# A change to a kernel

A Trainium2 kernel in raw Bass. Each change is traced through the code before it is run; then its result is given, and at the end why.

## The kernel

This version passes the check below. Parts that the changes do not touch are left out, as marked.

~~~python
from contextlib import ExitStack
import concourse.bass as bass
from concourse import mybir
ALU = mybir.AluOpType
ACT = mybir.ActivationFunctionType
F32 = mybir.dt.float32
F32R = mybir.dt.float32r
BF16 = mybir.dt.bfloat16
I32 = mybir.dt.int32
AX = mybir.AxisListType
P = 128
EPS = 1e-5
BIG = 1000000.0
ROUND = 12582912.0
def passed(eng, sem):
    eng.sem_inc(sem)
def split_dma(eng, out, in_, parts, sem):
    even = parts // 16 * 16
    eng.dma_start(out[0:even], in_[0:even]).then_inc(sem, 16)
    eng.dma_start(out[even:parts], in_[even:parts]).then_inc(sem, 16)
def over_tiles(eng, step, n):
    step(0, 0, 0, False)
# ... lines 23 to 27 left out
def gps_layer(nc, x, src, dst, gnn_w, attn_l, attn_r, wq, wkv, wproj, bproj,
              gate_w, gate_b, w1, b1, w2, b2, out):
    N, D = x.shape
    H, DH = attn_l.shape
    E, _, F = w1.shape
    QH = 8
    QD = D // QH
    KC = D // P
    T, J = 125, 4
    TS = T * J
    NS = N // TS
    assert NS * TS == N and NS % 2 == 1
    CAP = -(-5 * N // (4 * E))
    T3 = 124
    TS3 = T3 * J
    ST = -(-CAP // TS3)
    ROWS = ST * TS3
    NF = F // P
    HW = DH + E
    TW = H * HW + H
    XW = TW + H + E
    MW = D + E
    GW = D + 2
    table = nc.dram_tensor("graph_table", [N, TW], F32, kind="Internal").ap()
    table_l = nc.dram_tensor("alpha_l_table", [N, H], F32, kind="Internal").ap()
    NB = E * ROWS // T3
    base = ExitStack()
    def sb_in(stack, name, shape, dt=F32):
        return stack.enter_context(nc.sbuf_tensor(name, shape, dt))
    def ps_in(stack, name, shape):
        return stack.enter_context(nc.psum_tensor(name, shape, F32))
    def sem_in(stack, name):
        return stack.enter_context(nc.semaphore(name))
    def tok(t, s, w):
        return t[bass.ds(s * TS, TS), :].rearrange("(p j) w -> p j w", j=J)
    def wide(a, n):
        dims = list(a.shape)
# ... lines 65 to 67 left out
    with base:
# ... lines 69 to 78 left out
        row_at = sb("row_at", [T3, NB], I32)
# ... lines 80 to 93 left out
        ones_b = sb("ones_b", [T, T], BF16)
        base_b = sb("base_b", [1, J * E], BF16)
        prob = sb("prob", [T3, NB])
        s_pool_passed = sem_in(base, "s_pool_passed")
        s_dve_passed = sem_in(base, "s_dve_passed")
        s_act_passed = sem_in(base, "s_act_passed")
        late = ExitStack()
        q_all = sb_in(late, "q_all", [P, KC, N])
        with ExitStack() as ph, nc.Block() as block:
            def sb1(name, shape, dt=F32):
                return sb_in(ph, name, shape, dt)
            wqkvp = q_all[:, 0, N - 4 * KC * D:N].rearrange("p (n c i) -> p n c i", n=4, c=KC)
            attn_bc = q_all[:, 1, N - 2 * D:N].rearrange("p (n i) -> p n i", n=2)
# ... lines 107 to 147 left out
            s_w_in = sem_in(ph, "s_w_in")
# ... lines 149 to 187 left out
            def _(sp):
                def load_x(s, par):
                    split_dma(sp, x_sb[:, par, :, 0:D], tok(x, s, D), T, x_in[par])
                load_x(0, 0)
                for n, w in enumerate((wq, wkv[0:D, :], wkv[D:2 * D, :], wproj)):
                    sp.dma_start(wqkvp[:, n, :, :], w.rearrange("(c p) i -> p c i", p=P)).then_inc(s_w_in, 16)
                sp.dma_start(wg_raw, gnn_w.rearrange("(c p) o -> p c o", p=P)).then_inc(s_w_in, 16)
                sp.dma_start(gate_in, gate_w.rearrange("(c p) e -> p c e", p=P)).then_inc(s_w_in, 16)
                for n, a in enumerate((attn_r, attn_l)):
                    sp.dma_start(attn_bc[:, n, :], a.rearrange("(a h) d -> a (h d)", a=1).partition_broadcast(P))\
                      .then_inc(s_w_in, 16)
                load_x(1, 1)
                for n, idx in enumerate((src, dst)):
                    sp.dma_start(idx_all[:, :, n, :], idx[0:N].rearrange("(s p j) -> p s j", p=T, j=J))\
                      .then_inc(s_later_in, 16)
                sp.dma_start(gate_bc[:, :], gate_b.rearrange("(a e) -> a e", a=1).partition_broadcast(T))\
                  .then_inc(s_later_in, 16)
                sp.dma_start(b_row[:, :], bproj.rearrange("(a n) -> a n", a=1)).then_inc(s_later_in, 16)
                for par in range(2):
                    for j in range(J):
                        sp.dma_start(x_sb[T:T + 1, par, j, 0:D], bproj.rearrange("(a n) -> a n", a=1)).then_inc(s_later_in, 16)
                def step(s, par, h, last, load):
                    if load:
                        sp.wait_ge(s_xn_ready, s + 1)
                        load_x(s + 2, par)
                    sp.wait_ge(s_tab_ready, J * (s + 1))
                    split_dma(sp, tok(table, s, TW), tab_sb[:, par, :, 0:TW], T, tab_out[par])
                    sp.dma_start(tok(table_l, s, H), tab_sb[:, par, :, TW:TW + H]).then_inc(tab_out[par], 16)
                step(0, 0, 0, False, True)
                step(1, 1, 0, False, True)
                with sp.Fori(1, (NS - 3) // 2) as i:
                    step(2 * i, 0, i, False, True)
                    step(2 * i + 1, 1, i, False, True)
                step(NS - 3, 0, (NS - 3) // 2, False, True)
                step(NS - 2, 1, 0, False, False)
                step(NS - 1, 0, 0, True, False)
                sp.wait_ge(tab_out[0], 48 * (NS // 2 + 1))
                sp.wait_ge(tab_out[1], 48 * (NS // 2))
                sp.wait_ge(s_later_in, 16 * (4 + 2 * J))
# ... lines 227 to 289 left out
            def _(act):
                def xn_high(s, par):
                    act.wait_ge(s_xn_ready, s + 1)
                    act.activation(xn_hi[:, par, :, 0:D], xn[:, :, :], ACT.Copy).then_inc(s_xnhi_ready, 1)
                act.wait_ge(s_const1, 1)
                xn_high(0, 0)
                for n, o in enumerate((wq_hi, wk_hi, wv_t, wp_t)):
                    act.wait_ge(s_w_t, n + 1)
                    act.activation(o[:, :, 0:D], psR[n][:, :].rearrange("p (c o) -> p c o", c=KC), ACT.Copy)\
                       .then_inc(s_wsplit, 1)
                act.wait_ge(s_prep_mm, 1)
                act.activation(wg_t, psG[1][:, :].rearrange("p (c o) -> p c o", c=KC), ACT.Copy).then_inc(s_wgt, 1)
                act.wait_ge(s_wa, 4)
                act.wait_ge(s_prep, 6)
                act.activation(wx_hi[:, :, :], wx_f[:, :, :], ACT.Copy).then_inc(s_wsplit, 1)
                def step(s, par, h, last):
                    act.wait_ge(s_t_done, s + 1)
                    for c in range(KC):
                        act.activation(xt_hi[:, c, :], psT[c][:, 0:TS], ACT.Copy).then_inc(s_hit_done, 1)
                    for c in range(KC):
                        act.wait_ge(s_q_mm, KC * s + c + 1)
                        act.wait_ge(s_q_done, KC * s)
                        act.activation(eq[:, c, :], psR[c][:, 0:TS], ACT.Exp).then_inc(s_eq_exp, 1)
                    for n in range(2):
                        act.wait_ge(s_k_mm, 2 * s + n + 1)
                        act.wait_ge(s_k_done, 2 * s)
                        act.activation(ek[:, n, :, :], psR[2 + n][0:T, :].rearrange("p (j o) -> p j o", j=2),
                                       ACT.Exp).then_inc(s_ek_exp, 1)
                    for n in range(2):
                        act.wait_ge(s_k_done, 2 * s + n + 1)
                        act.wait_ge(s_g_done, s)
                        act.activation(k_hi[:, 2 * n:2 * n + 2, :], kf[:, n, :, :], ACT.Copy).then_inc(s_khi_done, 1)
                    if not last:
                        act.wait_ge(s_g_done, s)
                        xn_high(s + 1, 1 - par)
                    for j in range(J):
                        act.wait_ge(s_xt_mm, J * s + j + 1)
                        if j == 0:
                            act.wait_ge(tab_out[par], 48 * h)
                            if not (isinstance(s, int) and s < 2):
                                act.wait_ge(s_xl_done, s - 1)
                        act.activation(tab_sb[:, par, j, :], psR[j][0:T, 0:XW], ACT.Copy).then_inc(s_tab_ready, 1)
                over_tiles(act, step, NS)
# ... lines 333 to 549 left out
        with ExitStack() as ph, nc.Block() as block:
            def sb2(name, shape, dt=F32):
                return sb_in(ph, name, shape, dt)
            HJ = J * QH
# ... lines 554 to 622 left out
            s_q_cur = sem_in(ph, "s_q_cur")
# ... lines 624 to 629 left out
            s_qp_done = sem_in(ph, "s_qp_done")
# ... lines 631 to 651 left out
            NATT, NPR, NLG, NROUTE, NPLACE, NAWAY = 7, 3, 3, 11, 4, 9
            def over_steps(eng, step):
                step(0, 0, 0, 2)
                step(1, 1, 0, 2)
                with eng.Fori(1, (NS - 3) // 2) as i:
                    step(2 * i, 0, i, 2)
                    step(2 * i + 1, 1, i, 2)
                step(NS - 3, 0, (NS - 3) // 2, 2)
                step(NS - 2, 1, (NS - 3) // 2, 1)
                step(NS - 1, 0, NS // 2, 0)
            @block.sync
            def _(sp):
                def load(s, par):
                    split_dma(sp, x_sb[:, par, :, 0:D], tok(x, s, D), T, x_in[par])
                load(0, 0)
                load(1, 1)
                def step(s, par, h, ahead):
                    sp.wait_ge(s_x2_ready, 2 * (s + 1))
                    split_dma(sp, tok(out, s, D), xd[:, par, :, :], T, x_out[par])
                    if ahead == 2:
                        sp.wait_ge(s_mix_mm, 2 * (s + 1))
                        load(s + 2, par)
                over_steps(sp, step)
                for par in range(2):
                    sp.wait_ge(x_out[par], 32 * (NS // 2 + (1 - par)))
            @block.gpsimd
            def _(pool):
                def idx_of(s, par, n):
                    pool.wait_ge(gat[par], 32 * J * n)
                    nc.gpsimd.tensor_copy(idx[:, par, :, :], idx_all[:, bass.ds(s, 1), :, :].rearrange("p a n j -> p (a n) j"))\
                      .then_inc(s_idx, 1)
                def gather(s, par):
                    pool.wait_ge(s_idx, s + 1)
                    passed(pool, s_pool_passed)
                    for n, (to, of) in enumerate(((gl, table_l), (gx, table))):
                        for j in range(J):
                            pool.indirect_dma_start(out=to[:, par, j, :], out_offset=None, in_=of,
                                                    in_offset=bass.IndirectOffsetOnAxis(ap=idx[:, par, n, j:j + 1], axis=0))\
                                .then_inc(gat[par], 16)
                def xl_of(s, par):
                    pool.wait_ge(s_mix_mm, 2 * (s - 1))
                    nc.gpsimd.tensor_copy(x_sb[0:T, par, :, D:MW],
                                          xl_all[:, bass.ds(s, 1), :, :].rearrange("p a j e -> p (a j) e")).then_inc(s_xl, 1)
                def token_of(s):
                    pool.wait_ge(s_at_ready, 3 * J * s)
                    passed(pool, s_pool_passed)
                    nc.gpsimd.tensor_scalar(tokn[:, :], tokn[:, :], float(TS), None, ALU.add).then_inc(s_token, 1)
                    nc.gpsimd.tensor_scalar(ntokn[:, :], ntokn[:, :], float(TS), None, ALU.subtract).then_inc(s_token, 1)
                idx_of(0, 0, 0)
                idx_of(1, 1, 0)
                gather(0, 0)
                gather(1, 1)
                idx_of(2, 0, 1)
                pool.wait_ge(s_bg_done, 2)
                for s in range(2):
                    nc.gpsimd.tensor_copy(x_sb[0:T, s, :, D:MW], xl_all[:, s, :, :]).then_inc(s_xl, 1)
                def step(s, par, h, ahead):
                    if ahead == 2:
                        pool.wait_ge(s_pr, NPR * s + 1)
                        gather(s + 2, par)
                        if not (isinstance(s, int) and s + 3 >= NS):
                            idx_of(s + 3, 1 - par, h + par + 1)
                        xl_of(s + 2, par)
                    token_of(s)
                over_steps(pool, step)
            @block.scalar
            def _(act):
                for c in range(KC):
                    act.wait_ge(s_gt_mm, KC)
                    act.activation(gt_sb[:, c, :], psB[c][:, 0:D], ACT.Copy).then_inc(s_gt_sb_done, 1)
                def inverse_t(s):
                    act.wait_ge(s_inv_mm, s + 1)
                    act.wait_ge(s_b_mm, KC * s)
                    act.activation(inv_t[:, :], inv_at, ACT.Copy).then_inc(s_inv_t, 1)
                def q_copy(s):
                    act.wait_ge(s_d_mm, s)
                    act.activation(q_cur[:, :, :], q_all[:, :, bass.ds(s * TS, TS)], ACT.Copy).then_inc(s_q_cur, 1)
                q_copy(0)
                q_copy(1)
                inverse_t(0)
                for c in range(KC):
                    act.wait_ge(s_mixw_mm, KC)
                    act.activation(mix_w[:, c, :], psM[:, KC + c, 0:MW], ACT.Copy).then_inc(s_mixw_set, 1)
                def att_exp(s):
                    act.wait_ge(s_att, NATT * s + 4)
                    act.activation(att2[:, :, :], att2[:, :, :], ACT.Exp).then_inc(s_att_exp, 1)
                def root(s):
                    act.wait_ge(s_aggr2, J * (s + 1))
                    act.wait_ge(s_rstd2, s)
                    act.activation(std[:, :], mv[:, :, 1], ACT.Sqrt, bias=eps2[:, :]).then_inc(s_std2, 1)
                def logit_exp(s):
                    act.wait_ge(s_route, NROUTE * s + 3)
                    act.activation(lex[:, :, :], lex[:, :, :], ACT.Exp).then_inc(s_l_exp, 1)
                def one_hots(s):
                    act.wait_ge(s_place, NPLACE * (s + 1))
                    act.wait_ge(s_perm_mm, s)
                    act.wait_ge(s_at_ready, 3 * J * s)
                    act.activation(nprb[:, :], prb[:, :], ACT.Copy, scale=-1.0).then_inc(s_away, 1)
                    passed(act, s_act_passed)
                    for j in range(J):
                        act.activation(away[:, j, 0:T3], upto[:, 0:T3], ACT.Abs, bias=row[:, j:j + 1], scale=-1.0)\
                           .then_inc(s_away, 1)
                    for j in range(J):
                        act.activation(away[:, j, T3:T3 + NB], upto[:, T3:T3 + NB], ACT.Abs, bias=blk[:, j:j + 1],
                                       scale=-1.0).then_inc(s_away, 1)
                    act.wait_ge(s_away, NAWAY * (s + 1))
                    act.wait_ge(s_token, 2 * (s + 1))
                    passed(act, s_act_passed)
                    for j in range(J):
                        act.activation(at_row[:, j, :], away[:, j, 0:T3], ACT.Relu, bias=1.0, scale=-1.0)\
                           .then_inc(s_at_ready, 1)
                        for n, (v, nv) in enumerate(((tokn, ntokn), (prb, nprb))):
                            act.activation(at_block[:, j, n, :], away[:, j, T3:T3 + NB], ACT.Relu, bias=v[:, j:j + 1],
                                           scale=nv[:, j:j + 1]).then_inc(s_at_ready, 1)
                def step(s, par, h, ahead):
                    root(s)
                    if ahead > 0:
                        inverse_t(s + 1)
                    logit_exp(s)
                    if ahead > 0:
                        att_exp(s + 1)
                    if ahead > 1:
                        q_copy(s + 2)
                    one_hots(s)
                att_exp(0)
                over_steps(act, step)
            @block.vector
            def _(dve):
# ... lines 780 to 800 left out
                def q_scaled(s):
                    dve.wait_ge(s_mix_mm, 2 * s)
                    for c in range(KC):
                        dve.wait_ge(s_b_mm, KC * s + c + 1)
                        nc.vector.tensor_tensor(qp[:, c, :], psB[c][:, 0:TS], q_all[:, c, bass.ds(s * TS, TS)], ALU.mult)\
                          .then_inc(s_qp_done, 1)
                def att_scores(s, par, n):
                    dve.wait_ge(gat[par], 32 * J * n)
# ... lines 809 to 813 left out
                    dve.wait_ge(s_att, NATT * s + 2)
                    nc.vector.tensor_reduce(atm[:, :], att2[:, :, :], axis=AX.X, op=ALU.max).then_inc(s_att, 1)
                    dve.wait_ge(s_att, NATT * s + 3)
                    nc.vector.tensor_tensor(att2[:, :, :], att2[:, :, :], wide(atm[:, :], H), ALU.subtract)\
# ... lines 818 to 932 left out
            def _(pe):
# ... lines 934 to 975 left out
                def den_spread(s):
                    pe.wait_ge(s_inv_t, s + 1)
                    pe.wait_ge(s_qp_done, KC * s)
                    for c in range(KC):
                        for j in range(J):
# ... lines 981 to 991 left out
                def mix(s):
                    pe.wait_ge(s_qp_done, KC * (s + 1))
                    for j in range(J):
                        for kc in range(KC):
                            ins = nc.tensor.matmul(psM[0:T, j, 0:MW], qp[:, kc, j * T:(j + 1) * T], mix_w[:, kc, :],
                                                   start=False, stop=kc == KC - 1)
                        if j % 2:
                            ins.then_inc(s_mix_mm, 1)
                def positions(s, ahead):
                    pe.wait_ge(s_route, NROUTE * s + 7)
                    pe.wait_ge(s_inv_t, s + 2 if ahead > 0 else NS)
                    nc.tensor.matmul(pos_at, ones_b[0:1, :], base_b[0:1, :], start=True, stop=False)
                    for k in range(1, J):
# ... lines 1005 to 1011 left out
                def listed(s, last):
                    pe.wait_ge(s_at_ready, 3 * J * (s + 1))
                    for j in range(J):
                        ins = nc.tensor.matmul(psP[0:T3, 0:2 * NB], at_row[:, j, :],
                                               at_block[:, j, :, :].rearrange("p n b -> p (n b)"),
                                               start=isinstance(s, int) and s == 0 and j == 0, stop=last and j == J - 1)
                    ins.then_inc(s_perm_mm, 1)
                def step(s, par, h, ahead):
                    if not (isinstance(s, int) and s == 0):
                        listed(s - 1, False)
# ... lines 1022 to 1033 left out
                q_ksum(1)
                x_part(0, 0, 1)
                mix(0)
                pe.wait_ge(s_bg_done, 2)
                over_steps(pe, step)
                listed(NS - 1, True)
        late.close()
        late.close()
        with ExitStack() as ph, nc.Block() as block:
            def sb3(name, shape, dt=F32):
                return sb_in(ph, name, shape, dt)
            NG = E * ST
            wraw = sb3("wraw", [P, KC * F + NF * D])
            w1_raw = wraw[:, 0:KC * F].rearrange("p (c f) -> p c f", c=KC)
            w2_raw = wraw[:, KC * F:].rearrange("p (c d) -> p c d", c=NF)
            w1_hi = sb3("w1_hi", [P, KC, F], F32R)
            w1_lo = sb3("w1_lo", [P, KC, F], F32R)
            w2_hi = sb3("w2_hi", [P, NF, D], F32R)
            w2_lo = sb3("w2_lo", [P, NF, D], F32R)
            b1_rows = sb3("b1_rows", [E * NF, P])
            b1_sb = sb3("b1_sb", [P, E * NF])
            b2_bc = sb3("b2_bc", [T3, E, D])
            xr = sb3("xr", [T3, ST, J, D])
            st6 = sb3("st6c", [T3, J, 6])
            mv = sb3("mvc", [T3, J, 2])
            std = sb3("std", [T3, J])
            rstd = sb3("rstdc", [T3, J])
            nmr = sb3("nmrc", [T3, J])
            eps_c = sb3("eps_c", [P, 1])
            xn3 = sb3("xn3", [T3, J, D])
            xt_hi = sb3("xt3_hi", [P, 2, KC, TS3], F32R)
            xt_lo = sb3("xt3_lo", [P, 2, KC, TS3], F32R)
            hf = sb3("hf", [P, 4, TS3])
            h_hi = sb3("h_hi", [P, 4, TS3], F32R)
            h_lo = sb3("h_lo", [P, 4, TS3], F32R)
            yb = sb3("yb", [T3, J, D])
            ys = sb3("ys", [T3, J, D])
            top = sb3("top", [T3, J, D])
            bottom = sb3("bottom", [T3, J, D])
            yc = sb3("yc", [T3, J, D])
            fin = sb3("fin", [T3, J, D], I32)
            o_sb = sb3("o_sb", [T3, 2, J, D])
            from_i = sb3("from_i", [T3, ST, J], I32)
            to_i = sb3("to_i", [T3, 2, J], I32)
            psX = [ps_in(ph, f"psX3{c}", [P, 512]) for c in range(KC)]
            psH = [ps_in(ph, f"psH{c}", [P, 512]) for c in range(2)]
            psY = [[ps_in(ph, f"psY{p}{c}", [P, 512]) for c in range(J // 2)] for p in range(2)]
            s_b_in = sem_in(ph, "s_b_in")
            s_b2_in = sem_in(ph, "s_b2_in")
            s_w_in = sem_in(ph, "s_w_in")
            s_w1hi = sem_in(ph, "s_w1hi")
            s_w1lo = sem_in(ph, "s_w1lo")
            s_w2hi = sem_in(ph, "s_w2hi")
            s_w2lo = sem_in(ph, "s_w2lo")
            s_xr_in0 = sem_in(ph, "s_xr_in0")
# ... lines 1089 to 1106 left out
            s_ys_done = sem_in(ph, "s_ys_done")
            s_limits_done = sem_in(ph, "s_limits_done")
            s_fin_done = sem_in(ph, "s_fin_done")
            s_yz_done = sem_in(ph, "s_yz_done")
            s_yp_done = sem_in(ph, "s_yp_done")
            s_o_ready = sem_in(ph, "s_o_ready")
            s_xr_clear = sem_in(ph, "s_xr_clear")
            s_from = sem_in(ph, "s_from")
            s_to = sem_in(ph, "s_to")
            s_sc0 = sem_in(ph, "s_sc0")
            s_sc1 = sem_in(ph, "s_sc1")
            s_eps_set = sem_in(ph, "s_eps_set")
            s_b1_t = sem_in(ph, "s_b1_t")
            s_b1_set = sem_in(ph, "s_b1_set")
            xr_in, sc = [s_xr_in0, s_xr_in1, s_xr_in2, s_xr_in3], [s_sc0, s_sc1]
            LAG = 3
            def over_experts(eng, body):
                body(0, False)
                with eng.Fori(1, E - 1) as e:
                    body(e, False)
                body(E - 1, True)
            def is_first(e, st):
                return isinstance(e, int) and e == 0 and st == 0
            @block.sync
            def _(sp):
                def load_w(e):
                    w1e = w1[bass.ds(e, 1), :, :].rearrange("a (c p) f -> p (a c) f", p=P)
                    w2e = w2[bass.ds(e, 1), :, :].rearrange("a (c p) d -> p (a c) d", p=P)
                    sp.dma_start(w1_raw, w1e).then_inc(s_w_in, 16)
                    sp.dma_start(w2_raw, w2e).then_inc(s_w_in, 16)
                sp.dma_start(b1_rows[:, :], b1.rearrange("e (c p) -> (e c) p", p=P)).then_inc(s_b_in, 16)
                load_w(0)
                sp.dma_start(b2_bc[:, :, :], b2.rearrange("(a e) d -> a (e d)", a=1).partition_broadcast(T3)
                             ).then_inc(s_b2_in, 16)
                def body(e, last):
                    for st in range(ST):
                        if st == 1 and not last:
                            for sem in (s_w1hi, s_w1lo, s_w2hi, s_w2lo):
                                sp.wait_ge(sem, NF * (e + 1))
                            load_w(e + 1)
                over_experts(sp, body)
                sp.wait_ge(sc[0], 16 * J * (NG // 2))
                sp.wait_ge(sc[1], 16 * J * (NG // 2))
            @block.gpsimd
            def _(pool):
                def gather(g, slot):
                    if not isinstance(g, int) or g >= ST:
                        pool.wait_ge(s_o_ready, g - ST + 1)
                    else:
                        pool.wait_ge(s_xr_clear, g + 1)
                    nc.gpsimd.tensor_copy(from_i[:, slot, :], row_at[:, bass.ds(J * g, J)]).then_inc(s_from, 1)
                    pool.wait_ge(s_from, g + 1)
                    passed(pool, s_pool_passed)
                    for j in range(J):
                        pool.indirect_dma_start(out=xr[:, slot, j, :], out_offset=None, in_=out,
                                                in_offset=bass.IndirectOffsetOnAxis(ap=from_i[:, slot, j:j + 1], axis=0),
                                                bounds_check=N - 1, oob_is_err=False).then_inc(xr_in[slot], 16)
                def scatter(n, par, used):
                    pool.wait_ge(sc[par], 16 * J * used)
                    nc.gpsimd.tensor_copy(to_i[:, par, :], row_at[:, bass.ds(J * (n - 1), J)]).then_inc(s_to, 1)
                    pool.wait_ge(s_to, n)
                    pool.wait_ge(s_o_ready, n)
                    passed(pool, s_pool_passed)
                    for j in range(J):
                        pool.indirect_dma_start(out=out, in_=o_sb[:, par, j, :], in_offset=None,
                                                out_offset=bass.IndirectOffsetOnAxis(ap=to_i[:, par, j:j + 1], axis=0),
                                                bounds_check=N - 1, oob_is_err=False).then_inc(sc[par], 16)
                for g in range(ST):
                    gather(g, g)
                def body(e, last):
                    for st in range(ST):
                        if not is_first(e, st):
                            scatter(ST * e + st, 1 - st % 2, e * (ST // 2) + (st - 1) // 2)
                            if not (last and st > 0):
                                gather(ST * e + st + ST - 1, (st - 1) % ST)
                over_experts(pool, body)
                scatter(NG, 1, NG // 2 - 1)
            @block.scalar
            def _(act):
                def split_w1(f, n):
                    act.wait_ge(s_w_in, 32 * n)
                    act.activation(w1_hi[:, :, f * P:(f + 1) * P], w1_raw[:, :, f * P:(f + 1) * P], ACT.Copy)\
                       .then_inc(s_w1hi, 1)
                def split_w2(f, n):
                    act.wait_ge(s_w_in, 32 * n)
                    act.activation(w2_hi[:, f, :], w2_raw[:, f, :], ACT.Copy).then_inc(s_w2hi, 1)
                def root(g):
                    act.wait_ge(s_aggr, J * (g + 1))
                    act.wait_ge(s_rstd_ready, g)
                    act.activation(std[:, :], mv[:, :, 1], ACT.Sqrt, bias=eps_c[0:T3, :]).then_inc(s_std_ready, 1)
                def normal(g, slot):
                    act.wait_ge(s_nmr_ready, g + 1)
                    act.wait_ge(s_t_done, g)
                    for j in range(J):
                        ins = act.activation(xn3[:, j, :], xr[:, slot, j, :], ACT.Identity, bias=nmr[:, j:j + 1],
                                             scale=rstd[:, j:j + 1])
                    ins.then_inc(s_xn_ready, 1)
                def high_t(g, par):
                    act.wait_ge(s_t_done, g + 1)
                    for c in range(KC):
                        act.activation(xt_hi[:, par, c, :], psX[c][:, 0:TS3], ACT.Copy).then_inc(s_hit, 1)
                act.wait_ge(s_eps_set, 1)
                root(0)
                normal(0, 0)
                high_t(0, 0)
                act.wait_ge(s_b1_t, 1)
                act.activation(b1_sb[:, :], psY[0][0][:, 0:E * NF], ACT.Copy).then_inc(s_b1_set, 1)
                act.wait_ge(s_b1_set, 1)
                for f in range(NF):
                    split_w1(f, 1)
                def times_prob(n, pair):
                    if pair == 0:
                        act.wait_ge(s_yp_done, n - 1)
                        act.wait_ge(s_limits_done, 2 * (n - 1))
                        act.wait_ge(s_fin_done, n - 1)
                    act.wait_ge(s_yb_done, 2 * (n - 1) + pair + 1)
                    for j in range(2 * pair, 2 * pair + 2):
                        ins = act.activation(ys[:, j, :], yb[:, j, :], ACT.Copy, scale=prob[:, bass.ds(J * (n - 1) + j, 1)])
                    ins.then_inc(s_ys_done, 1)
                def body(e, last):
                    for st in range(ST):
                        g, par = ST * e + st, st % 2
                        end = last and st == ST - 1
                        for f in range(NF):
                            act.wait_ge(s_h_mm, NF * g + f + 1)
                            if not (is_first(e, st) and f < 4):
                                act.wait_ge(s_hlo_ready, NF * g + f - 3)
                                act.wait_ge(s_w2_mm, NF * g + f - 3)
                            passed(act, s_act_passed)
                            act.activation(h_hi[:, f % 4, :], psH[f % 2][:, 0:TS3], ACT.Relu,
                                           bias=b1_sb[:, bass.ds(e * NF + f, 1)]).then_inc(s_hhi_ready, 1)
                            act.activation(hf[:, f % 4, :], psH[f % 2][:, 0:TS3], ACT.Relu,
                                           bias=b1_sb[:, bass.ds(e * NF + f, 1)]).then_inc(s_hf_ready, 1)
                            if is_first(e, st):
                                split_w2(f, 1)
                            if f == 1 and not end:
                                root(g + 1)
                            if f in (2, 3) and not is_first(e, st):
                                times_prob(g, f - 2)
                            if f == 4 and not end:
                                normal(g + 1, (st + 1) % ST)
                            if f == 6 and not end:
                                high_t(g + 1, 1 - par)
                            if st == ST - 1 and not last:
                                split_w1(f, e + 2)
                                if f >= LAG:
                                    act.wait_ge(s_w2_mm, NF * g + f - LAG + 1)
                                    split_w2(f - LAG, e + 2)
                            if st == 0 and f < LAG and not is_first(e, 0):
                                act.wait_ge(s_w2_mm, NF * g - LAG + f + 1)
                                split_w2(NF - LAG + f, e + 1)
                over_experts(act, body)
                for pair in range(2):
                    times_prob(NG, pair)
            @block.vector
            def _(dve):
                for g in range(ST):
                    nc.vector.memset(xr[:, g, :, :], 0.0).then_inc(s_xr_clear, 1)
                nc.vector.memset(eps_c[:, :], EPS).then_inc(s_eps_set, 1)
                def split_w1(f, n):
                    dve.wait_ge(s_w1hi, NF * (n - 1) + f + 1)
                    nc.vector.tensor_tensor(w1_lo[:, :, f * P:(f + 1) * P], w1_raw[:, :, f * P:(f + 1) * P],
                                            w1_hi[:, :, f * P:(f + 1) * P].bitcast(F32), ALU.subtract).then_inc(s_w1lo, 1)
                def split_w2(f, n):
                    dve.wait_ge(s_w2hi, NF * (n - 1) + f + 1)
                    nc.vector.tensor_tensor(w2_lo[:, f, :], w2_raw[:, f, :], w2_hi[:, f, :].bitcast(F32),
                                            ALU.subtract).then_inc(s_w2lo, 1)
                def stats(g, slot, n):
                    dve.wait_ge(xr_in[slot], 16 * J * n)
                    for j in range(J):
                        nc.vector.bn_stats(st6[:, j, :], xr[:, slot, j, :]).then_inc(s_stats, 1)
                    dve.wait_ge(s_xn_ready, g)
                    dve.wait_ge(s_stats, J * (g + 1))
# ... lines 1280 to 1282 left out
                def scales(g):
                    dve.wait_ge(s_std_ready, g + 1)
                    nc.vector.reciprocal(rstd[:, :], std[:, :]).then_inc(s_rstd_ready, 1)
                    dve.wait_ge(s_rstd_ready, g + 1)
                    nc.vector.scalar_tensor_tensor(nmr[:, :], mv[:, :, 0], -1.0, rstd[:, :], ALU.mult, ALU.mult)\
                      .then_inc(s_nmr_ready, 1)
                def low_t(g, par):
                    for c in range(KC):
                        dve.wait_ge(s_hit, KC * g + c + 1)
                        nc.vector.tensor_tensor(xt_lo[:, par, c, :], psX[c][:, 0:TS3], xt_hi[:, par, c, :].bitcast(F32),
                                                ALU.subtract).then_inc(s_lot, 1)
                stats(0, 0, 1)
                scales(0)
                low_t(0, 0)
                for f in range(NF):
                    split_w1(f, 1)
                dve.wait_ge(s_b2_in, 16)
                dve.wait_ge(s_b1_set, 1)
                def limits(n):
                    dve.wait_ge(s_ys_done, 2 * n)
                    nc.vector.tensor_scalar(top[:, :, :], ys[:, :, :], 1e4, 1e4, ALU.is_ge, ALU.mult)\
                      .then_inc(s_limits_done, 1)
                    nc.vector.tensor_scalar(bottom[:, :, :], ys[:, :, :], -1e4, 1e4, ALU.is_le, ALU.mult)\
                      .then_inc(s_limits_done, 1)
                def finite(n):
# ... lines 1308 to 1310 left out
                    dve.wait_ge(s_o_ready, n - 1)
                    nc.vector.tensor_tensor(yc[:, :, :], top[:, :, :], bottom[:, :, :], ALU.subtract).then_inc(s_yz_done, 1)
                def keep_finite(n):
                    dve.wait_ge(s_yz_done, n)
                    dve.wait_ge(s_fin_done, n)
                    passed(dve, s_dve_passed)
                    nc.vector.copy_predicated(yc[:, :, :], fin[:, :, :], ys[:, :, :]).then_inc(s_yp_done, 1)
                def sums(n, par, slot, used):
                    dve.wait_ge(sc[par], 16 * J * used)
                    dve.wait_ge(s_yp_done, n)
                    nc.vector.tensor_tensor(o_sb[:, par, :, :], yc[:, :, :], xr[:, slot, :, :], ALU.add)\
# ... lines 1322 to 1330 left out
                def body(e, last):
                    for st in range(ST):
                        g, par = ST * e + st, st % 2
                        end = last and st == ST - 1
                        after = not is_first(e, st)
                        for f in range(NF):
                            if f == 2 and after:
                                with_bias(g, 1 - par, e if st else e - 1)
                            dve.wait_ge(s_hhi_ready, NF * g + f + 1)
                            dve.wait_ge(s_hf_ready, NF * g + f + 1)
                            if not (is_first(e, st) and f < 4):
                                dve.wait_ge(s_w2_mm, NF * g + f - 3)
                            nc.vector.tensor_tensor(h_lo[:, f % 4, :], hf[:, f % 4, :], h_hi[:, f % 4, :].bitcast(F32),
                                                    ALU.subtract).then_inc(s_hlo_ready, 1)
                            if is_first(e, st):
                                split_w2(f, 1)
                            if f == 0 and not end:
                                stats(g + 1, (st + 1) % ST, e + 1 + (st + 1) // ST)
                            if f == 1 and not end:
                                scales(g + 1)
                            if f == 4 and after:
                                limits(g)
                            if f == 5 and after:
                                finite(g)
                            if f == 6 and not end:
                                low_t(g + 1, 1 - par)
                            if f == 6 and after:
                                keep_finite(g)
                            if f == 7 and after:
                                sums(g, 1 - par, (st - 1) % ST, e * (ST // 2) + (st - 1) // 2)
                            if st == ST - 1 and not last:
                                split_w1(f, e + 2)
                                if f >= LAG:
                                    split_w2(f - LAG, e + 2)
                            if st == 0 and f < LAG and not is_first(e, 0):
                                split_w2(NF - LAG + f, e + 1)
# ... lines 1367 to 1373 left out
            def _(pe):
                def transposes(g):
                    pe.wait_ge(s_xn_ready, g + 1)
                    pe.wait_ge(s_hit, KC * g)
                    pe.wait_ge(s_lot, KC * g)
                    for c in range(KC):
                        for j in range(J):
                            ins = nc.tensor.transpose(psX[c][:, j * T3:(j + 1) * T3], xn3[:, j, c * P:(c + 1) * P],
                                                      ident[0:T3, 0:T3])
                    ins.then_inc(s_t_done, 1)
                pe.wait_ge(s_b_in, 16)
                nc.tensor.transpose(psY[0][0][:, 0:E * NF], b1_rows[:, :], ident[0:E * NF, 0:E * NF]).then_inc(s_b1_t, 1)
                transposes(0)
                pe.wait_ge(s_b1_set, 1)
                def second(e, st, f):
                    g, par = ST * e + st, st % 2
                    if f == 0 and not (isinstance(e, int) and e == 0 and st < 2):
                        pe.wait_ge(s_yb_done, 2 * (g - 1))
                    if st == 0:
                        pe.wait_ge(s_w2hi, NF * e + f + 1)
                        pe.wait_ge(s_w2lo, NF * e + f + 1)
                    pe.wait_ge(s_hhi_ready, NF * g + f + 1)
                    pe.wait_ge(s_hlo_ready, NF * g + f + 1)
                    for j in range(J):
                        for n, (hh, w) in enumerate(((h_hi, w2_hi), (h_hi, w2_lo), (h_lo, w2_hi))):
                            ins = nc.tensor.matmul(psY[par][j // 2][0:T3, (j % 2) * D:(j % 2 + 1) * D],
                                                   hh[:, f % 4, j * T3:(j + 1) * T3], w[:, f, :],
                                                   start=f == 0 and n == 0 and j % 2 == 0,
                                                   stop=f == NF - 1 and n == 2 and j % 2 == 1)
                    ins.then_inc(s_w2_mm, 1)
                def body(e, last):
                    for st in range(ST):
                        g, par = ST * e + st, st % 2
                        for f in range(NF):
                            if f == 0:
                                pe.wait_ge(s_hit, KC * (g + 1))
                                pe.wait_ge(s_lot, KC * (g + 1))
                            if st == 0:
                                pe.wait_ge(s_w1hi, NF * e + f + 1)
                                pe.wait_ge(s_w1lo, NF * e + f + 1)
                            if not (is_first(e, st) and f < 2):
                                pe.wait_ge(s_hf_ready, NF * g + f - 1)
                                pe.wait_ge(s_hhi_ready, NF * g + f - 1)
                            n = 0
                            for w, xt in ((w1_hi, xt_hi), (w1_lo, xt_hi), (w1_hi, xt_lo)):
                                for kc in range(KC):
                                    ins = nc.tensor.matmul(psH[f % 2][:, 0:TS3], w[:, kc, f * P:(f + 1) * P],
                                                           xt[:, par, kc, :], start=n == 0, stop=n == 3 * KC - 1)
                                    n += 1
                            ins.then_inc(s_h_mm, 1)
                            if f == 6 and not (last and st == ST - 1):
                                transposes(g + 1)
                            if f >= 2:
                                second(e, st, f - 2)
                            elif not is_first(e, st):
                                second(e if st else e - 1, (st - 1) % ST, NF + f - 2)
                over_experts(pe, body)
                for f in range(NF - 2, NF):
                    second(E - 1, ST - 1, f)
_INS = ["x", "src", "dst", "L0_gnn_weight", "L0_gnn_attn_l", "L0_gnn_attn_r", "L0_mix_Wq", "L0_mix_Wkv",
        "L0_mix_Wproj", "L0_mix_bproj", "L0_ffn_gate_w", "L0_ffn_gate_b", "L0_ffn_w1", "L0_ffn_b1",
        "L0_ffn_w2", "L0_ffn_b2"]
def kernel(**inputs):
    import numpy as _np
    import concourse.bacc as _bacc
    from concourse import mybir as _mybir
# ... lines 1440 to 1442 left out
    for name in _INS:
        a = _np.ascontiguousarray(inputs[name])
        arrays[f"in_{name}"] = a
        args.append(nc.dram_tensor(f"in_{name}", a.shape, _mybir.dt.from_np(a.dtype), kind="ExternalInput").ap())
    out = nc.dram_tensor("out_0", arrays["in_x"].shape, _mybir.dt.float32, kind="ExternalOutput").ap()
# ... lines 1448 to 1451 left out
~~~

## The check

Each version is built for the chip and then run in the instruction-level simulator with its race detector on. The run must end, and the outputs must be finite and agree with the reference within bounds. A version can fail by a data race, a semaphore race, a deadlock, NaN or inf, wrong values, a read of memory that it has not written, or a refusal by the build. The simulator fills memory that was never written with NaN and refuses most reads of bytes that still belong to an earlier tile.

## Change 1, to the kernel above

~~~diff
--- before.py
+++ after.py
@@ -1,3 +1,4 @@
+import math
 from contextlib import ExitStack
 import concourse.bass as bass
 from concourse import mybir
@@ -97,6 +98,7 @@
         s_pool_passed = sem_in(base, "s_pool_passed")
         s_dve_passed = sem_in(base, "s_dve_passed")
         s_act_passed = sem_in(base, "s_act_passed")
+        s_first_in = sem_in(base, "s_first_in")
         late = ExitStack()
         q_all = sb_in(late, "q_all", [P, KC, N])
         with ExitStack() as ph, nc.Block() as block:
@@ -661,6 +663,19 @@
                 step(NS - 1, 0, NS // 2, 0)
             @block.sync
             def _(sp):
+                def first_expert():
+                    sp.wait_ge(s_qp_done, KC * (NS - 3))
+                    sp.wait_ge(s_q_cur, NS - 3)
+                    w1_end, w2_end = KC * F, KC * F + NF * D
+                    b2_end, b1_end = w2_end + E * D, w2_end + E * D + P
+                    sp.dma_start(q_all[:, 0, 0:w1_end].rearrange("p (c f) -> p c f", c=KC),
+                                 w1[0:1, :, :].rearrange("a (c p) f -> p (a c) f", p=P)).then_inc(s_first_in, 16)
+                    sp.dma_start(q_all[:, 0, w1_end:w2_end].rearrange("p (c d) -> p c d", c=NF),
+                                 w2[0:1, :, :].rearrange("a (c p) d -> p (a c) d", p=P)).then_inc(s_first_in, 16)
+                    split_dma(sp, q_all[:, 0, w2_end:b2_end].rearrange("p (a n) -> p a n", a=1),
+                              b2.rearrange("(a e) d -> a (e d)", a=1).partition_broadcast(T3), T3, s_first_in)
+                    sp.dma_start(q_all[0:E * NF, 0, b2_end:b1_end], b1.rearrange("e (c p) -> (e c) p", p=P))\
+                      .then_inc(s_first_in, 16)
                 def load(s, par):
                     split_dma(sp, x_sb[:, par, :, 0:D], tok(x, s, D), T, x_in[par])
                 load(0, 0)
@@ -671,6 +686,8 @@
                     if ahead == 2:
                         sp.wait_ge(s_mix_mm, 2 * (s + 1))
                         load(s + 2, par)
+                    if ahead == 2 and isinstance(s, int) and s == NS - 3:
+                        first_expert()
                 over_steps(sp, step)
                 for par in range(2):
                     sp.wait_ge(x_out[par], 32 * (NS // 2 + (1 - par)))
@@ -714,6 +731,8 @@
                         xl_of(s + 2, par)
                     token_of(s)
                 over_steps(pool, step)
+                pool.wait_ge(s_qp_done, KC * (NS - 3))
+                nc.gpsimd.memset(q_all[0:T3, 0, KC * F + NF * D + E * D + P:KC * F + NF * D + E * D + P + ST * J * D], 0.0)
             @block.scalar
             def _(act):
                 for c in range(KC):
@@ -1038,48 +1057,56 @@
                 over_steps(pe, step)
                 listed(NS - 1, True)
         late.close()
-        late.close()
         with ExitStack() as ph, nc.Block() as block:
             def sb3(name, shape, dt=F32):
                 return sb_in(ph, name, shape, dt)
+            space = q_all[:, :, :].rearrange("p c n -> p (c n)")
+            used = [0]
+            def carve(parts, *dims):
+                n = math.prod(dims)
+                a = space[0:parts, used[0]:used[0] + n]
+                used[0] += n
+                assert used[0] <= KC * N
+                names = "abc"[:len(dims)]
+                if len(dims) == 1:
+                    return a
+                return a.rearrange(f"p ({' '.join(names)}) -> p {' '.join(names)}", **dict(zip(names, dims)))
             NG = E * ST
-            wraw = sb3("wraw", [P, KC * F + NF * D])
+            wraw = carve(P, KC * F + NF * D)
             w1_raw = wraw[:, 0:KC * F].rearrange("p (c f) -> p c f", c=KC)
             w2_raw = wraw[:, KC * F:].rearrange("p (c d) -> p c d", c=NF)
             w1_hi = sb3("w1_hi", [P, KC, F], F32R)
             w1_lo = sb3("w1_lo", [P, KC, F], F32R)
             w2_hi = sb3("w2_hi", [P, NF, D], F32R)
             w2_lo = sb3("w2_lo", [P, NF, D], F32R)
-            b1_rows = sb3("b1_rows", [E * NF, P])
+            b2_bc = carve(T3, E, D)
+            b1_rows = carve(E * NF, P)
             b1_sb = sb3("b1_sb", [P, E * NF])
-            b2_bc = sb3("b2_bc", [T3, E, D])
-            xr = sb3("xr", [T3, ST, J, D])
+            xr = carve(T3, ST, J, D)
             st6 = sb3("st6c", [T3, J, 6])
             mv = sb3("mvc", [T3, J, 2])
             std = sb3("std", [T3, J])
             rstd = sb3("rstdc", [T3, J])
             nmr = sb3("nmrc", [T3, J])
             eps_c = sb3("eps_c", [P, 1])
-            xn3 = sb3("xn3", [T3, J, D])
+            xn3 = carve(T3, J, D)
             xt_hi = sb3("xt3_hi", [P, 2, KC, TS3], F32R)
             xt_lo = sb3("xt3_lo", [P, 2, KC, TS3], F32R)
-            hf = sb3("hf", [P, 4, TS3])
+            hf = carve(P, 4, TS3)
             h_hi = sb3("h_hi", [P, 4, TS3], F32R)
             h_lo = sb3("h_lo", [P, 4, TS3], F32R)
-            yb = sb3("yb", [T3, J, D])
-            ys = sb3("ys", [T3, J, D])
-            top = sb3("top", [T3, J, D])
-            bottom = sb3("bottom", [T3, J, D])
-            yc = sb3("yc", [T3, J, D])
+            yb = carve(T3, J, D)
+            ys = carve(T3, J, D)
+            top = carve(T3, J, D)
+            bottom = carve(T3, J, D)
+            yc = carve(T3, J, D)
             fin = sb3("fin", [T3, J, D], I32)
-            o_sb = sb3("o_sb", [T3, 2, J, D])
+            o_sb = carve(T3, 2, J, D)
             from_i = sb3("from_i", [T3, ST, J], I32)
             to_i = sb3("to_i", [T3, 2, J], I32)
             psX = [ps_in(ph, f"psX3{c}", [P, 512]) for c in range(KC)]
             psH = [ps_in(ph, f"psH{c}", [P, 512]) for c in range(2)]
             psY = [[ps_in(ph, f"psY{p}{c}", [P, 512]) for c in range(J // 2)] for p in range(2)]
-            s_b_in = sem_in(ph, "s_b_in")
-            s_b2_in = sem_in(ph, "s_b2_in")
             s_w_in = sem_in(ph, "s_w_in")
             s_w1hi = sem_in(ph, "s_w1hi")
             s_w1lo = sem_in(ph, "s_w1lo")
@@ -1110,7 +1137,6 @@
             s_yz_done = sem_in(ph, "s_yz_done")
             s_yp_done = sem_in(ph, "s_yp_done")
             s_o_ready = sem_in(ph, "s_o_ready")
-            s_xr_clear = sem_in(ph, "s_xr_clear")
             s_from = sem_in(ph, "s_from")
             s_to = sem_in(ph, "s_to")
             s_sc0 = sem_in(ph, "s_sc0")
@@ -1120,6 +1146,11 @@
             s_b1_set = sem_in(ph, "s_b1_set")
             xr_in, sc = [s_xr_in0, s_xr_in1, s_xr_in2, s_xr_in3], [s_sc0, s_sc1]
             LAG = 3
+            def loaded(eng, n):
+                if isinstance(n, int) and n == 1:
+                    eng.wait_ge(s_first_in, 80)
+                else:
+                    eng.wait_ge(s_w_in, 32 * (n - 1))
             def over_experts(eng, body):
                 body(0, False)
                 with eng.Fori(1, E - 1) as e:
@@ -1134,10 +1165,6 @@
                     w2e = w2[bass.ds(e, 1), :, :].rearrange("a (c p) d -> p (a c) d", p=P)
                     sp.dma_start(w1_raw, w1e).then_inc(s_w_in, 16)
                     sp.dma_start(w2_raw, w2e).then_inc(s_w_in, 16)
-                sp.dma_start(b1_rows[:, :], b1.rearrange("e (c p) -> (e c) p", p=P)).then_inc(s_b_in, 16)
-                load_w(0)
-                sp.dma_start(b2_bc[:, :, :], b2.rearrange("(a e) d -> a (e d)", a=1).partition_broadcast(T3)
-                             ).then_inc(s_b2_in, 16)
                 def body(e, last):
                     for st in range(ST):
                         if st == 1 and not last:
@@ -1150,16 +1177,17 @@
             @block.gpsimd
             def _(pool):
                 def gather(g, slot):
-                    if not isinstance(g, int) or g >= ST:
+                    if isinstance(g, int) and g < ST:
+                        at = row_at[:, J * g:J * (g + 1)]
+                    else:
+                        at = from_i[:, slot, :]
                         pool.wait_ge(s_o_ready, g - ST + 1)
-                    else:
-                        pool.wait_ge(s_xr_clear, g + 1)
-                    nc.gpsimd.tensor_copy(from_i[:, slot, :], row_at[:, bass.ds(J * g, J)]).then_inc(s_from, 1)
-                    pool.wait_ge(s_from, g + 1)
-                    passed(pool, s_pool_passed)
+                        nc.gpsimd.tensor_copy(at, row_at[:, bass.ds(J * g, J)]).then_inc(s_from, 1)
+                        pool.wait_ge(s_from, g - ST + 1)
+                        passed(pool, s_pool_passed)
                     for j in range(J):
                         pool.indirect_dma_start(out=xr[:, slot, j, :], out_offset=None, in_=out,
-                                                in_offset=bass.IndirectOffsetOnAxis(ap=from_i[:, slot, j:j + 1], axis=0),
+                                                in_offset=bass.IndirectOffsetOnAxis(ap=at[:, j:j + 1], axis=0),
                                                 bounds_check=N - 1, oob_is_err=False).then_inc(xr_in[slot], 16)
                 def scatter(n, par, used):
                     pool.wait_ge(sc[par], 16 * J * used)
@@ -1184,11 +1212,11 @@
             @block.scalar
             def _(act):
                 def split_w1(f, n):
-                    act.wait_ge(s_w_in, 32 * n)
+                    loaded(act, n)
                     act.activation(w1_hi[:, :, f * P:(f + 1) * P], w1_raw[:, :, f * P:(f + 1) * P], ACT.Copy)\
                        .then_inc(s_w1hi, 1)
                 def split_w2(f, n):
-                    act.wait_ge(s_w_in, 32 * n)
+                    loaded(act, n)
                     act.activation(w2_hi[:, f, :], w2_raw[:, f, :], ACT.Copy).then_inc(s_w2hi, 1)
                 def root(g):
                     act.wait_ge(s_aggr, J * (g + 1))
@@ -1206,14 +1234,14 @@
                     for c in range(KC):
                         act.activation(xt_hi[:, par, c, :], psX[c][:, 0:TS3], ACT.Copy).then_inc(s_hit, 1)
                 act.wait_ge(s_eps_set, 1)
+                for f in range(NF):
+                    split_w1(f, 1)
+                act.wait_ge(s_b1_t, 1)
+                act.activation(b1_sb[:, :], psY[0][0][:, 0:E * NF], ACT.Copy).then_inc(s_b1_set, 1)
                 root(0)
                 normal(0, 0)
                 high_t(0, 0)
-                act.wait_ge(s_b1_t, 1)
-                act.activation(b1_sb[:, :], psY[0][0][:, 0:E * NF], ACT.Copy).then_inc(s_b1_set, 1)
                 act.wait_ge(s_b1_set, 1)
-                for f in range(NF):
-                    split_w1(f, 1)
                 def times_prob(n, pair):
                     if pair == 0:
                         act.wait_ge(s_yp_done, n - 1)
@@ -1260,8 +1288,6 @@
                     times_prob(NG, pair)
             @block.vector
             def _(dve):
-                for g in range(ST):
-                    nc.vector.memset(xr[:, g, :, :], 0.0).then_inc(s_xr_clear, 1)
                 nc.vector.memset(eps_c[:, :], EPS).then_inc(s_eps_set, 1)
                 def split_w1(f, n):
                     dve.wait_ge(s_w1hi, NF * (n - 1) + f + 1)
@@ -1291,12 +1317,12 @@
                         dve.wait_ge(s_hit, KC * g + c + 1)
                         nc.vector.tensor_tensor(xt_lo[:, par, c, :], psX[c][:, 0:TS3], xt_hi[:, par, c, :].bitcast(F32),
                                                 ALU.subtract).then_inc(s_lot, 1)
+                for f in range(NF):
+                    split_w1(f, 1)
                 stats(0, 0, 1)
                 scales(0)
                 low_t(0, 0)
-                for f in range(NF):
-                    split_w1(f, 1)
-                dve.wait_ge(s_b2_in, 16)
+                dve.wait_ge(s_first_in, 80)
                 dve.wait_ge(s_b1_set, 1)
                 def limits(n):
                     dve.wait_ge(s_ys_done, 2 * n)
@@ -1381,7 +1407,7 @@
                             ins = nc.tensor.transpose(psX[c][:, j * T3:(j + 1) * T3], xn3[:, j, c * P:(c + 1) * P],
                                                       ident[0:T3, 0:T3])
                     ins.then_inc(s_t_done, 1)
-                pe.wait_ge(s_b_in, 16)
+                pe.wait_ge(s_first_in, 80)
                 nc.tensor.transpose(psY[0][0][:, 0:E * NF], b1_rows[:, :], ident[0:E * NF, 0:E * NF]).then_inc(s_b1_t, 1)
                 transposes(0)
                 pe.wait_ge(s_b1_set, 1)
@@ -1430,6 +1456,7 @@
                 over_experts(pe, body)
                 for f in range(NF - 2, NF):
                     second(E - 1, ST - 1, f)
+        late.close()
 _INS = ["x", "src", "dst", "L0_gnn_weight", "L0_gnn_attn_l", "L0_gnn_attn_r", "L0_mix_Wq", "L0_mix_Wkv",
         "L0_mix_Wproj", "L0_mix_bproj", "L0_ffn_gate_w", "L0_ffn_gate_b", "L0_ffn_w1", "L0_ffn_b1",
         "L0_ffn_w2", "L0_ffn_b2"]
~~~

### Trace

1. The hunks in order.
 - `import math`, used by `carve`.
 - `s_first_in` joins the `base` stack.
 - Phase 2 SP gains `first_expert`, five DMAs into `q_all[:, 0, ...]`, called at s = NS-3.
 - Phase 2 Pool gains one wait and a memset of `q_all[0:T3, 0, ...]`.
 - `late.close()` moves past phase 3. `carve` places wraw, b2_bc, b1_rows, xr, xn3, hf, yb, ys, top, bottom, yc and o_sb in `q_all`.
 - `s_b_in`, `s_b2_in` and `s_xr_clear` go. `loaded` replaces the `s_w_in` thresholds, and SP's initial loads go.
 - `gather` uses `row_at` directly for g < ST and counts `s_from` from ST.
 - Scalar and Vector prologues are reordered, and the xr memsets go. Vector and PE wait for `s_first_in` at 80.

2. Shapes. `psR[n]` viewed `(c o)` with width 512 and c=KC gives D=256, KC=2. Branches up to `f == 7` with the four-slot ring fit NF=8, F=1024. Four `xr_in` entries give ST=4. E=8 is plausible: 64 rows in b1_rows and NB=128. ST=4 then needs CAP of 1489 to 1984, and with NS odd N is 10500, 11500 or 12500. T3=124 gives 1984 slots, close to CAP=1954 of N=12500, NS=25. N itself is not printed.

3. Do carved offsets match the prefetch offsets? Carve order gives wraw 0..4096, b2_bc 4096..6144, b1_rows 6144..6272, xr 6272..10368. In `first_expert`, `w1_end`=2048, `w2_end`=4096, `b2_end`=6144, `b1_end`=6272. The memset starts at KC*F+NF*D+E*D+P=6272 and covers ST*J*D=4096 elements. All agree, and all sit inside chunk 0, whose flat columns start at 0.

4. Does the carve fit? After xr: xn3 ends at 11392, hf at 13376, five buffers at 18496, o_sb at 20544. KC*N is 25000 (21000 at the smallest candidate), so `assert used[0] <= KC * N` holds. hf may cross column N, but `p c n -> p (c n)` is contiguous inside a partition, so no partition is stepped.

5. SBUF in phase 3. What remains in sb3 is about 32768 for the weight halves, 15872 for xt, 15872 for h, 4096 for fin, and under 1 KiB of small tensors, near 69 KB. With `q_all` at 100000 bytes this is about 169 KB plus base. Base is partly left out, so no exact total forms. The visible base tensors are small (row_at 512 B, prob 512 B), leaving over 30 KB below the roughly 208 KiB usable.

6. Can the prefetch overwrite live q columns? The readers printed are `q_scaled` (`q_all[:, c, bass.ds(s * TS, TS)]`) and `q_copy`. SP waits `s_qp_done` at KC*(NS-3)=44 and `s_q_cur` at 22, so tiles 0..21 are read, columns below 11000. The DMAs reach 6272. Even NS=21 gives 9000. Both waits close the write-after-read.

7. Can the Pool memset overwrite live columns? It ends at 10368, tile 20 for N=12500. `s_qp_done` at 44 covers Vector through tile 21. There is no `s_q_cur` wait on Pool. Preceding `token_of(NS-1)` waits `s_at_ready` at 3*J*(NS-1)=288. That count comes from `one_hots(NS-2)` on Scalar, issued after `q_copy(NS-1)`, and Scalar is a strict FIFO. Closed for Scalar. For a smaller N the Vector wait would stop short at 9000 or 10000 columns; the T3 choice points to 12500, so this stays a residual question about size.

8. Could the new SP waits block? At step NS-3 SP has already waited `s_mix_mm` at 2*(NS-2), and `mix(NS-3)` needs `s_qp_done` at KC*(NS-2), above 44. `q_copy` of tile NS-4 is issued at Scalar step NS-6. Nothing upstream depends on SP here except later stores, so no cycle arises.

9. Semaphore total: w1 16, w2 16, `split_dma` 32 (112 and 12 partitions), b1 16, sum 80. Every consumer waits the full 80, so no partial count from overlapping DMAs is trusted. The semaphore lives in `base` and survives the phase change. The b2 source keeps its broadcast, sliced on dim 0; the earlier code already paired a `[T3, E, D]` destination with an `(e d)` source.

10. Does the memset finish before phase 3 gathers write xr? It carries no increment. Separating them is the end of `nc.Block()`. The passing code has that boundary too, between the phase 2 writes of `prob` and `row_at` and their reads in phase 3, and ahead of the old `load_w(0)` DMA, which landed in space that phase 2 engines had used. Engine work is finished at the boundary; here SP's DMAs need explicit waits, and the open ones are guarded by `s_first_in`. The removed `s_xr_clear` wait is replaced by this boundary, and padding rows skipped by `bounds_check` in the first ST gathers still find zeros.

11. `gather`: for g=0..3 offsets are `row_at[:, J*g:J*(g+1)]`, int32, `[T3, 1]` each. `row_at` is not written in the printed phase 3 lines. For g=4 the copy raises `s_from` to 1, wait g-ST+1=1. At e=1, st=0, g=7 gives 4, and this is the fourth copy. At the last expert, st=0, g=31 gives 28, and 32-4=28 copies exist. The reuse of `from_i` still follows `s_o_ready`.

12. `loaded`: expert 0 uses n=1 and `s_first_in`. At e=0, st=3, n=2 waits 32, which `load_w(1)` supplies. At e=6, n=8 waits 224, seven loads. The delayed `split_w2(NF - LAG + f, e + 1)` at e=1 has n=2, 32 again. In the loop n is an expression, so the second branch is taken correctly. Vector's reads of raw weights follow `s_w1hi`/`s_w2hi`, which Scalar raises after loading.

13. Prologue cycle? Scalar: eps, eight `split_w1`, `s_b1_t`, b1_sb, root(0). Vector: eps memset, eight `split_w1` following `s_w1hi`, then stats(0), scales, low_t. PE: 80, b1 transpose, transposes(0) after `s_xn_ready` 1. root(0) needs stats(0), which needs only Scalar's eight splits and gather 0. scales needs root, normal needs scales, transposes needs normal, high_t needs transposes. No back edge. `second` into `psY[0][0]` still follows `s_b1_set`.

14. Other carved buffers: yb, ys, top, bottom, yc, hf, xn3 and o_sb have no printed phase 2 writer under the carved view, and their phase 3 producers and semaphores are unchanged; each has its own range. The bodies of `with_bias` and `finite` are left out. Using `row_at`, `q_all` and `s_qp_done` by name is in scope. `late` closes after the phase 3 stack, last in first out.

15. Weighing: no certain fault was found. The riskiest new access is the Pool memset of `q_all` columns 6272..10368, closed by `pool.wait_ge(s_qp_done, KC * (NS - 3))` for NS=25 and by the `s_at_ready` wait for Scalar, with the block boundary ordering it before the gathers. What remains is the unprinted N, base size and hidden readers of `q_all`. The forecast is a pass.

Verdict before the run: it passes the check (chance of passing: 84 in 100).

### Result

The version read memory that it had not written, or went out of bounds.

~~~text
RuntimeError: Attempt to read data for sbuf tensor q_all (id: 32) accessed memory that's potentially conflicting with
  - w1_hi (line 57, 
~~~

## Trying a fix

The message names two SBUF tensors: the read is of `q_all`, and bytes it touches now also belong to `w1_hi`; the rest of the message is cut. The kernel before the change closed `late` twice ahead of phase 3. Change 1 deletes only the second `late.close()` and adds one after phase 3. The first still runs after `listed(NS - 1, True)`, so `q_all` is released before `sb3("w1_hi", ...)` allocates, and the added close finds an empty stack. `carve` then views released space, and phase 3's reads of it, such as `w1_raw`, meet `w1_hi`. Step 1 states that the close moves past phase 3, which the code does not do. The repair must keep `q_all` allocated through phase 3. Removing the remaining early close does that, and the final one releases it.

~~~diff
--- before.py
+++ after.py
@@ -1057,5 +1057,4 @@
                 over_steps(pe, step)
                 listed(NS - 1, True)
-        late.close()
         with ExitStack() as ph, nc.Block() as block:
             def sb3(name, shape, dt=F32):
~~~

With the early close gone, phase 3 allocates beside `q_all` instead of inside it, and `late` still closes in stack order, after `ph`. Space is the new risk: about 69 KB of `sb3` tensors beside about 100 KB for N=12500, plus a base that is partly left out. A second risk is the Pool memset, which carries no increment and rests on the block boundary before the gathers. Both look sound, so a pass is likely. Chance of passing: 86 in 100.

The patched version passed the check.

The pass confirms that one close, after phase 3, keeps `q_all` allocated and that the phase 3 tensors fit beside it; the patched version was not run on a chip. The patch cures the fault, adds no wait and gives up no part of change 1. The pass covers the tested size only and does not show how much space is left. No other printed close runs before the last use of `q_all`.

## Why change 1 failed

The rule that decides comes from the message and the code: a handle such as `space = q_all[:, :, :]` does not keep its memory. Once the stack that holds the tensor closes, a later allocation may take the bytes, and once the later tensor has been written there the simulator refuses most reads of them through the old handle.

Before the change nothing in phase 3 used `q_all`, and each of its buffers was an `sb3` tensor of its own. The early release was therefore right, and the second `late.close()` acted on an empty stack.

A chip would be harmed too (not run). Both tensors are live in phase 3, and writes of `w1_hi` would land on `q_all`'s bytes, likely on carved data. Exact addresses are not printed, so which values break is open.

The trace in hindsight. Step 1 went wrong: "`late.close()` moves past phase 3". The hunk shows one `late.close()` as unchanged context directly above the deleted one. One deletion and one addition leave an early and a late call; the trace assumed a single call. Step 14 repeats this with "`late` closes after the phase 3 stack", which is true only of the second call.

Step 5 rests on it. Step 4 is right that the carve fits its columns, but step 5 adds `q_all` and the `sb3` tensors as separate space, and in the failing version they overlap. In the patched version the sum is the right one, and the pass bears out that it fits. Step 14's "each has its own range" held among the carved views only, not against the `sb3` tensors. Step 3's offsets are right, but in phase 3 they pointed into freed memory.

Counting the calls to `late.close()` before the third block would have shown this before the run. The semaphore counts of steps 9, 11 and 12 recount correctly.

To carry over. When a change extends a buffer's life by moving the close of its stack, count every close call left in the new file, context lines of the diff included, and confirm that none runs before the buffer's last use with an allocation in between.
